# A change to a kernel

A Trainium2 kernel in raw Bass. Each change is traced through the code before it is run; then its result is given, and at the end why.

## The inputs

From the reference program:

~~~python
kernel_name = 'mk_seq_postln_d1_jaxref_r8_3568e0'
~~~

The reference program's inputs, by name, type and shape:

~~~text
L0_attn_x: float32 [2, 1024, 128]
L0_attn_Wq: float32 [128, 128]
L0_attn_bq: float32 [128]
L0_attn_Wk: float32 [128, 128]
L0_attn_bk: float32 [128]
L0_attn_Wv: float32 [128, 128]
L0_attn_bv: float32 [128]
L0_attn_Wo: float32 [128, 128]
L0_attn_bo: float32 [128]
L0_attn_Wpk: float32 [128, 128]
L0_attn_bpk: float32 [128]
L0_attn_Wpq: float32 [128, 128]
L0_attn_bpq: float32 [128]
L0_attn_rel_emb: float32 [128, 128]
L0_ffn_W1: float32 [8, 128, 256]
L0_ffn_b1: float32 [8, 256]
L0_ffn_W3: float32 [8, 128, 256]
L0_ffn_b3: float32 [8, 256]
L0_ffn_W2: float32 [8, 256, 128]
L0_ffn_b2: float32 [8, 128]
L0_ffn_Wg: float32 [128, 8]
L0_ffn_bg: float32 [8]
L0_ffn_Wf: float32 [128, 128]
L0_ffn_bf: float32 [128]
~~~

## The kernel

This version passes the check below. Parts that the changes do not touch are left out, as marked.

~~~python
import concourse.bass as bass
from concourse import mybir
from contextlib import ExitStack
F32 = mybir.dt.float32
BF16 = mybir.dt.bfloat16
F32R = mybir.dt.float32r
ALU = mybir.AluOpType
ACT = mybir.ActivationFunctionType
AX_X = mybir.AxisListType.X
B, T, D = 2, 1024, 128
H, DK = 16, 8
P = 128
NT = T // P
UNITS = B * H
S = 128
# ... lines 16 to 18 left out
QH = 512
SCALE = 1.0 / 24.0 ** 0.5
LOW = -3.0e38
NE, HID = 8, 256
# ... lines 23 to 56 left out
def prologue(nc, a, scr, keep):
    ctx = ExitStack()
    with ctx:
        def sb(name, shape, dt=F32):
            return ctx.enter_context(nc.sbuf_tensor(name, shape, dt))
        def sem(name):
            return ctx.enter_context(nc.semaphore(name))
# ... lines 64 to 85 left out
        ps = [ctx.enter_context(nc.psum_tensor(f"pp{i}", [P, QH], F32)) for i in range(8)]
# ... lines 87 to 134 left out
        def _(pool):
# ... lines 136 to 163 left out
            for half, bound in ((0, HALF), (1, HALF + S)):
                m = keep["pmask"][half * HALF:(half + 1) * HALF, :]
                nc.gpsimd.affine_select(out=m, in_=m, compare_op=ALU.is_ge, fill=0.0,
                                        base=bound - 1 - half * HALF, pattern=[[-1, S]],
                                        channel_multiplier=-1).then_inc(masks, 1)
                pool.wait_ge(masks, 10 + half)
# ... lines 170 to 194 left out
        def _(pe):
            pe.wait_ge(ident_ready, 1)
            step = 0
            def bank():
                if step >= 8:
                    pe.wait_ge(copied, step - 7)
                return ps[step % 8]
# ... lines 202 to 218 left out
            def project(bb):
                nonlocal step
                for which in range(2):
                    for g in (2 * bb, 2 * bb + 1):
                        o = bank()
                        nc.tensor.matmul(o[:], wT[:, which, :], xT[:, g * QH:(g + 1) * QH], start=True, stop=True)\
# ... lines 225 to 235 left out
            for g in range(2):
                o = bank()
                for bb in range(B):
                    for which in range(2):
                        r0 = 4 * H * bb + 2 * H * which
                        last = nc.tensor.matmul(o[r0:r0 + 2 * H, :], ends[:, which, :],
                                                qk[:, which, bb * T + g * QH:bb * T + (g + 1) * QH],
# ... lines 243 to 258 left out
        def _(act):
            copies = [0]
            def evacuate(step):
                act.wait_ge(pe_bank, step + 1)
                o = ps[step % 8]
                if step < 4:
                    nc.scalar.activation(xT[:, step * QH:(step + 1) * QH], o[:], ACT.Copy).then_inc(copied, 1)
# ... lines 266 to 275 left out
                elif step < FAR_AT:
                    bb, i = (0, step - QK0) if step < POS else (1, step - QK1)
                    which, g = i // 2, 2 * bb + i % 2
                    nc.scalar.activation(qk[:, which, g * QH:(g + 1) * QH], o[:], ACT.Identity,
                                         bias=bias[:, which:which + 1]).then_inc(copied, 1)
                else:
                    g = step - FAR_AT
                    nc.scalar.activation(far[:, g * QH:(g + 1) * QH], o[:], ACT.Copy).then_inc(copied, 1)
# ... lines 284 to 315 left out
        def _(v):
# ... lines 317 to 321 left out
            def rest_parts(src, rem, out, done):
                step(nc.vector.tensor_tensor(rem, src, out[0], ALU.subtract))
                step(nc.vector.tensor_copy(out[1], rem))
                nc.vector.tensor_tensor(out[2], rem, out[1], ALU.subtract).then_inc(done, 1)
            def rest_of(c):
# ... lines 327 to 329 left out
                nc.vector.tensor_tensor(rest[:, c % 3, :], chunk_src(*CHUNKS[c]), chunk_part(*CHUNKS[c], 0),
                                        ALU.subtract).then_inc(rest_done, 1)
            def third(c):
                v.wait_ge(rest_done, c + 1)
                v.wait_ge(second_part, c + 1)
                nc.vector.tensor_tensor(chunk_part(*CHUNKS[c], 2), rest[:, c % 3, :], chunk_part(*CHUNKS[c], 1),
                                        ALU.subtract).then_inc(split, 1)
# ... lines 337 to 345 left out
            nc.vector.tensor_scalar(posrel[:, 0:S], pos[:, 0, :], pos[:, 0, 0:1], None, ALU.subtract)
            nc.vector.tensor_scalar(posrel[:, S:S + 1], pos[:, 1, 1:2], pos[:, 1, 0:1], None, ALU.subtract)
            step(nc.vector.tensor_scalar(posrel[:, S + 1:2 * S], pos[:, 1, 1:S], pos[:, 1, 0:1], None, ALU.subtract))
            for which, col, at in ((0, 0, 0), (0, S - 1, H), (1, 0, 0), (1, 1, H)):
                last = nc.vector.tensor_scalar(ends[:, which, at:at + H], hmask[:], pos[:, which, col:col + 1],
                                               None, ALU.mult)
# ... lines 352 to 363 left out
            for g in range(4):
                v.wait_ge(pe_bank, V_AT + g + 1)
                nc.vector.tensor_tensor(keep["v"][:, 4 * g:4 * g + 4, :],
                                        ps[(V_AT + g) % 8][:].rearrange("p (t d) -> p t d", d=D),
                                        bv_row[:].unsqueeze(1).to_broadcast([P, 4, D]), ALU.add).then_inc(v_done, 1)
def inverse_root(nc, step, work, var, out, done, part):
# ... lines 370 to 372 left out
    if part == 0:
        step(nc.vector.tensor_scalar(t1, var, EPS, None, ALU.add))
        step(nc.vector.tensor_scalar(t2.bitcast(I32), t1.bitcast(I32), 1, None, ALU.arith_shift_right))
        step(nc.vector.tensor_scalar(y.bitcast(I32), t2.bitcast(I32), -1, 0x5f3759df, ALU.mult, ALU.add))
    if part > 0:
        step(nc.vector.tensor_tensor(t2, y, y, ALU.mult))
        step(nc.vector.scalar_tensor_tensor(out=t2, in0=t2, scalar=-0.5, in1=t1, op0=ALU.mult, op1=ALU.mult))
        if part < 3:
            step(nc.vector.scalar_tensor_tensor(out=y, in0=t2, scalar=1.5, in1=y, op0=ALU.add, op1=ALU.mult))
        else:
            nc.vector.scalar_tensor_tensor(out=out, in0=t2, scalar=1.5, in1=y, op0=ALU.add, op1=ALU.mult).then_inc(done, 1)
def gate_part(nc, step, t, b, part, done):
    tiles = slice(b * NT, (b + 1) * NT)
# ... lines 386 to 389 left out
    if part == 0:
        step(nc.vector.tensor_reduce(gmax, logit, AX_X, ALU.max))
        nc.vector.tensor_tensor(logit, logit, gmax.unsqueeze(2).to_broadcast([P, NT, NE]), ALU.subtract).then_inc(done, 1)
    if part == 1:
        step(nc.vector.tensor_reduce(gmax, gate, AX_X, ALU.add))
        step(nc.vector.reciprocal(gmax, gmax))
        step(nc.vector.tensor_tensor(gate, gate, gmax.unsqueeze(2).to_broadcast([P, NT, NE]), ALU.mult))
# ... lines 397 to 400 left out
    if part == 4:
        lat = t["later"][:].rearrange("p e f -> p (e f)").unsqueeze(1).to_broadcast([P, NT, NE * NE])
        step(nc.vector.tensor_tensor(fl(t["ties"]), fl(t["ties"]), lat, ALU.mult))
    if part == 5:
        step(nc.vector.tensor_tensor(fl(t["beats"]), fl(t["beats"]), fl(t["ties"]), ALU.add))
    if part == 6:
        step(nc.vector.tensor_reduce(t["rank"][:], t["beats"][:], AX_X, ALU.add))
    if part == 7:
        rank = t["rank"][:]
        step(nc.vector.tensor_scalar(rank, rank, 1.5, None, ALU.is_lt))
        nc.vector.tensor_tensor(t["gwx"][:, b].rearrange("p e t -> p t e"), gate, rank, ALU.mult).then_inc(done, 1)
# ... lines 412 to 419 left out
def attention(nc, a, scr, keep):
    ctx = ExitStack()
    with ctx:
        def sb(name, shape, dt=F32):
            return ctx.enter_context(nc.sbuf_tensor(name, shape, dt))
        def sem(name):
            return ctx.enter_context(nc.semaphore(name))
# ... lines 427 to 445 left out
        pvs = [sb(f"pvs{i}", [P, QH]) for i in range(2)]
# ... lines 447 to 450 left out
        tps = [ctx.enter_context(nc.psum_tensor(f"tps{i}", [P, QH], F32)) for i in range(2)]
        pv = ctx.enter_context(nc.psum_tensor("pv", [P, QH], F32))
        misc = ctx.enter_context(nc.psum_tensor("misc", [P, QH], F32))
# ... lines 454 to 473 left out
        def natural_pieces(t):
# ... lines 475 to 477 left out
            for at, c0, c1, side in ((0, lo, edge, 0), (edge - lo, edge, hi, 1), (hi - lo, 0, lo, 0), (hi, hi, T, 1)):
                while c1 > c0:
                    n = min(c1 - c0, QH - at % QH)
                    if pieces and at % QH and pieces[-1][2:] == (c0, side):
# ... lines 482 to 504 left out
        mv, stats, rstd = keep["mv"], keep["stats"], keep["rstd"]
# ... lines 506 to 525 left out
        def _(sp):
# ... lines 527 to 588 left out
            sp.dma_start(keep["wf"][:], a["L0_ffn_Wf"]).then_inc(keep["wf_in"], 16)
        @block.gpsimd
        def _(pool):
# ... lines 592 to 611 left out
            def add_bias(b, done):
                x = keep["xb"][:, b * NT:(b + 1) * NT, :]
                nc.gpsimd.tensor_tensor(x, x, keep["bo_row"][:].unsqueeze(1).to_broadcast([P, NT, D]), ALU.add)\
# ... lines 615 to 620 left out
            for s in slots():
# ... lines 622 to 624 left out
                if NORM_AT <= s < NORM_AT + 2:
                    g = s - NORM_AT
                    pool.wait_ge(b0_inv, 1)
                    for i in range(4 * g, 4 * g + 4):
                        nc.gpsimd.tensor_scalar(keep["xb"][:, i, :], keep["xb"][:, i, :], mv[:, i, 0:1], rstd[:, i:i + 1],
                                                ALU.subtract, ALU.mult).then_inc(b0_norm, 1)
                if LOW_AT <= s < LOW_AT + 2:
                    g = s - LOW_AT
                    tiles = slice(4 * g, 4 * g + 4)
                    pool.wait_ge(p_done, len(PROJ_AT))
                    pool.wait_ge(p_copied, 4)
                    nc.gpsimd.tensor_tensor(x_lo[:, tiles, :], keep["ctx"][:, tiles, :], x_hi[:, tiles, :], ALU.subtract)\
                        .then_inc(keep["lo0_done"], 1)
                if s == BIAS_AT:
# ... lines 639 to 641 left out
                    nc.gpsimd.tensor_tensor(x, x, keep["bf"][:].unsqueeze(1).to_broadcast([P, NT, D]), ALU.add)\
                        .then_inc(keep["x1_bf0"], 1)
                if not unit(u):
                    if unit(s):
                        set_v(s)
                    if s == UNITS:
# ... lines 648 to 651 left out
                        for n, (w, hi, lo) in enumerate(((w3, w3_hi, w3_lo), (w1, w1_hi, w1_lo))):
                            pool.wait_ge(keep["w_hi_done"], n + 1)
                            nc.gpsimd.tensor_tensor(lo, w, hi, ALU.subtract).then_inc(keep["w_lo_done"], 1)
                    continue
                r = raw[u % 2]
                for kind in range(2):
# ... lines 658 to 665 left out
                    for t in range(NT):
                        last = nc.gpsimd.tensor_scalar(fix[:, t, :], mask[:], r[:, kind, t, col:col + 1], 0.0,
                                                       ALU.mult, ALU.add)
                    last.then_inc(fix_done, 1)
                    pool.wait_ge(fix_done, rel_count(u, kind))
                    nc.gpsimd.tensor_tensor(r[:, kind], r[:, kind], fix[:], ALU.subtract).then_inc(rel_done, 1)
        @block.tensor
        def _(pe):
            def natural(u, t):
# ... lines 675 to 692 left out
                for at, c0, c1, side in natural_pieces(t):
                    nc.tensor.matmul(o[:, at:at + c1 - c0], q[0:M_ROW, t * P:(t + 1) * P], k[0:M_ROW, side, c0:c1],
                                     start=at // QH not in started, stop=False, skip_group_check=True)
                    started.add(at // QH)
                c, x = t * P - lo, HALF + t // 2 * 2 * S + HALF
                nc.tensor.matmul(o[:, c:c + P], pk[:, t % 2, x:x + P], ident[:],
                                 start=False, stop=True, is_transpose=True, skip_group_check=True)
                x = (t + 1) // 2 * 2 * S
                ends = pk[:, (t + 1) % 2, x:x + 2 * HALF]
                if 0 < t < NT - 1:
                    both = o[:, HALF:HALF + 2 * 3 * HALF].rearrange("p (a c) -> p a c", a=2)[:, :, 0:HALF]
                    last = nc.tensor.matmul(both, ends, swap[:],
                                            start=False, stop=True, is_transpose=True, skip_group_check=True)
                else:
                    c = P if t == 0 else 0
                    last = nc.tensor.matmul(o[:, c:c + P], ends, ident[:],
                                            start=False, stop=True, is_transpose=True, skip_group_check=True)
                last.then_inc(nat_done, 1)
            def transposed(u, n):
                kt, half = n // 2, n % 2
# ... lines 713 to 722 left out
                h0, h1 = half * QH, (half + 1) * QH
                first, last = True, None
                n0, n1 = max(h0, (kt - 1) * P), min(h1, (kt + 2) * P)
                for side, c0, c1 in ((1, h0, min(h1, (kt - 1) * P)), (0, max(h0, (kt + 2) * P), h1)):
                    if c1 > c0:
                        last = nc.tensor.matmul(o[:, c0 - h0:c1 - h0], k[0:T_ROWS, side, kt * P:(kt + 1) * P],
                                                q[0:T_ROWS, c0:c1], start=first, stop=False, skip_group_check=True)
                        first = False
                if n1 > n0:
                    for qt, x0 in ((kt - 1, 2 * P), (kt, P), (kt + 1, 0)):
                        c = qt * P
                        if h0 <= c < h1 and 0 <= qt < NT:
                            last = nc.tensor.matmul(o[:, c - h0:c - h0 + P], G[:, qt, x0:x0 + P],
                                                    ident[:], start=first, stop=True,
                                                    is_transpose=True, skip_group_check=True)
                            first = False
                last.then_inc(t_done, 1)
            for s in slots():
                for t in range(NT):
# ... lines 742 to 783 left out
                    if t in RAW_AT and unit(s + 2):
                        u, r = s + 2, RAW_AT[t]
                        kind, half = r // 2, r % 2
# ... lines 787 to 796 left out
                        for i in range(4):
                            tt = 4 * half + i
# ... lines 799 to 826 left out
        def _(act):
            for s in slots():
                for t in range(NT):
# ... lines 830 to 862 left out
                    if t in RAW_AT and unit(s + 2):
                        u, r = s + 2, RAW_AT[t]
                        kind, half = r // 2, r % 2
# ... lines 866 to 869 left out
                        nc.scalar.activation(raw[u % 2][:, kind, 4 * half:4 * half + 4, :].rearrange("p t s -> p (t s)"),
# ... lines 871 to 882 left out
        def _(v):
# ... lines 884 to 886 left out
            for kind, (mask, col) in enumerate(((keep["cmask"], S - 1), (keep["pmask"], 0))):
# ... lines 888 to 891 left out
                for t in range(NT):
                    last = nc.vector.tensor_scalar(tmp[:, t, :], mask[:], r[:, kind, t, col:col + 1], None, ALU.mult)
                last.then_inc(fix_early, 1)
                v.wait_ge(fix_early, kind + 1)
                nc.vector.tensor_tensor(r[:, kind], r[:, kind], tmp, ALU.subtract).then_inc(rel_early, 1)
# ... lines 897 to 906 left out
            def finish(u):
                v.wait_ge(finT_done, u + 1)
                nc.vector.tensor_reduce(csum[:].rearrange("p (h t) n -> p h t n", h=2),
                                        misc[:].rearrange("p (t r h n) -> p h t n r", t=4, r=2, h=2)[:, :, :, 0:DK + 1, :],
                                        AX_X, ALU.add).then_inc(fin_step, 1)
# ... lines 912 to 915 left out
                nc.vector.tensor_tensor(keep["ctx"][:, b * NT:(b + 1) * NT, h * DK:(h + 1) * DK],
                                        csum[:, :, 0:DK], crec[:].unsqueeze(2).to_broadcast([P, NT, DK]),
                                        ALU.mult).then_inc(fin_done, 1)
            for s in slots():
                for t in range(NT):
                    if unit(s):
# ... lines 922 to 931 left out
                        x1 = x0 + hi - lo
                        nc.vector.tensor_tensor_reduce(out=near[u % 2][:, t, x0:x1], in0=nat[t % 2][:, 0:hi - lo],
                                                       in1=skew[u % 2][:, t, x0:x1], scale=1.0, scalar=LOW,
                                                       op0=ALU.add, op1=ALU.max,
# ... lines 936 to 939 left out
                    if s - 1 in PROJ_AT and PROJ_AT[s - 1][0] == "project" and 2 <= t < 6:
# ... lines 941 to 943 left out
                        nc.vector.bn_stats(stats[:, i, :], keep["xb"][:, i, :]).then_inc(b0_stat, 1)
                        if t == 5:
                            v.wait_ge(b0_stat, 4 * g + 4)
                            for i in range(4 * g, 4 * g + 4):
                                last = nc.vector.bn_aggr(mv[:, i, :], stats[:, i, :])
# ... lines 949 to 968 left out
                    if t in SUB_AT and unit(s - 1):
# ... lines 970 to 972 left out
                        for i in SUB_AT[t]:
                            lo, hi = near_cols(i)
                            g = near[u % 2][:, i, lo - (i - 1) * P:hi - (i - 1) * P]
                            nc.vector.tensor_scalar(g, g, m_hat[:, i:i + 1], None, ALU.add).then_inc(sub_done, 1)
                if unit(s):
# ... lines 978 to 985 left out
                    with nc.allow_low_precision(reason="second part of the maximum"):
                        nc.vector.tensor_reduce(mparts[:, 1, :], mx[:], AX_X, ALU.add, negate=True).then_inc(m_done, 1)
# ... lines 988 to 990 left out
                    nc.vector.tensor_reduce(m_hat[:], mparts[:, 0:2, :].rearrange("p a t -> p t a"), AX_X, ALU.add).then_inc(m_hat_done, 1)
                if s in PROJ_AT and PROJ_AT[s][0] == "project":
# ... lines 993 to 996 left out
                    nc.vector.tensor_tensor(x, misc[:], x, ALU.add).then_inc(p_read, 1)
                if s in PROJ_AT and PROJ_AT[s][0] == "gates":
                    v.wait_ge(p_done, len(PROJ_AT))
                    nc.vector.tensor_tensor(keep["logit"][:, 0:NT, :], misc[:, 0:NT * NE].rearrange("p (t e) -> p t e", e=NE),
                                            keep["bg"][:].unsqueeze(1).to_broadcast([P, NT, NE]), ALU.add)\
                        .then_inc(p_read, 1)
def ffn(nc, a, scr, keep, out):
    ctx = ExitStack()
    NTOK = B * NT
    GROUPS = NTOK // 4
    PAIRS = 3
    with ctx:
        def sb(name, shape, dt=F32):
            return ctx.enter_context(nc.sbuf_tensor(name, shape, dt))
        def sem(name):
            return ctx.enter_context(nc.semaphore(name))
# ... lines 1013 to 1015 left out
        w2 = keep["v"][:].rearrange("p (e c) o -> p e c o", c=2)
        w2_hi, w2_lo = (sb(n, [P, NE, 2, D], F32R) for n in ("w2_hi", "w2_lo"))
        b1, b3, wg, bg = (keep[n] for n in ("b1", "b3", "wg", "bg"))
        wf, bf, b2rep = keep["wf"], keep["bf"], keep["b2rep"]
        nmr = sb("nmr", [P, NTOK])
        tile_mask = sb("tile_mask", [NT * NE, NT])
        b2diag = sb("b2diag", [NT * NE, NT, D])
        xT = sb("xT2", [P, NT, P])
        y = keep["raw"][0][:].rearrange("p a t s -> p (a t) s")
        acc = keep["raw"][1][:].rearrange("p a t s -> p (a t s)").rearrange("p (g q) -> p g q", g=GROUPS)
        x1 = keep["xb"]
        stats, mv, rstd, logit, epsc = (keep[n] for n in ("stats", "mv", "rstd", "logit", "epsc"))
        gates = dict((n, keep[n]) for n in ("logit", "gate", "gmax", "rank", "gwx", "later"))
        pairs = keep["ctx"][:, 0:NT, :].rearrange("p t d -> p (t d)").rearrange("p (a t e f) -> p a t e f", a=2, t=NT, e=NE)
        gates["beats"], gates["ties"] = pairs[:, 0], pairs[:, 1]
        gate, gwx = keep["gate"], keep["gwx"]
        gwT = [sb(f"gwT{b}", [NT * NE, P]) for b in range(B)]
        h3b = [sb(f"h3b{i}", [P, QH]) for i in range(2)]
        hg = [sb(f"hg{i}", [P, 2, QH]) for i in range(2)]
        hf = [sb(f"hf{i}", [P, 2, QH]) for i in range(2)]
        h_hi, h_lo = (sb(n, [P, PAIRS, 2, QH], F32R) for n in ("h_hi", "h_lo"))
        gated = [sb(f"gated{i}", [P, QH]) for i in range(2)]
        weight = keep["probs"]
# ... lines 1039 to 1045 stand in the diff
        b2_in, wf_in, tm = keep["b2_in"], keep["wf_in"], sem("tm")
        ctxT, ctxT_c, proj, yadd = sem("ctxT"), sem("ctxT_c"), sem("proj"), sem("yadd")
        dv, rs, rt, rr, x1_done, x1_bf = (sem(n) for n in ("dv", "rs", "rt", "rr", "x1_done", "x1_bf"))
        st_done, x_lo_rest = sem("st_done"), sem("x_lo_rest")
        x1T, x1T_c, lg, lgc = sem("x1T"), sem("x1T_c"), sem("lg"), sem("lgc")
        glog, gexp, gwd, gwTd, gwTc, bd = (sem(n) for n in ("glog", "gexp", "gwd", "gwTd", "gwTc", "bd"))
        g_out = sem("g_out")
# ... lines 1053 to 1059 stand in the diff
        units = [(g, e, c) for g in range(GROUPS) for e in range(NE) for c in range(2)]
        PER_GROUP = 2 * NE
        LAST = len(units) - 1
        DOWN_LAG = 5
        entries = []
        for g in range(GROUPS):
            for e in (0, 1, 2, 3, 4, NE, 5, 6, 7):
                entries.append((g, e, PER_GROUP * g + (14 if e == NE else 2 * e + DOWN_LAG)))
        ENTRY = {(g, e): k for k, (g, e, _) in enumerate(entries)}
        def freed(k):
            g, e, _ = entries[k]
            at = k - (NE + 1) * g
            if e == NE:
                return added, NE * g + at
            return mixed, NE * g + at + 1 - (at > 5)
        def adds(k):
            return NE * (k // (NE + 1)) + k % (NE + 1)
        def wait_high(eng, n):
            if n // 2 < LAST // 2:
                eng.wait_ge(hid, n // 2 + 1)
            else:
                eng.wait_ge(last_hi, n % 2 + 1)
        def reused(eng, pair):
            if pair >= PAIRS:
                g, e, _ = units[2 * (pair - PAIRS)]
                eng.wait_ge(down, ENTRY[g, e] + 1)
        HALF_G = GROUPS // B
# ... lines 1087 to 1098 left out
        def group(halves, g):
            i = 4 * (g % HALF_G)
            return halves[g // HALF_G][:, i:i + 4, :]
        def tile1(g, i):
            return 4 * (g - HALF_G) + i
        @block.sync
        def _(sp):
            w2v = a["L0_ffn_W2"].rearrange("e (c p) o -> p e c o", p=P)
            for i in range(2):
                part = slice(i * NE // 2, (i + 1) * NE // 2)
                sp.dma_start(w2[:, part], w2v[:, part]).then_inc(w2_in[i], 16)
            def weights(g):
                half = g % HALF_G
                if g >= HALF_G:
                    sp.wait_ge(mixed, NE * (g - HALF_G + 1))
                for e0, e1, done in ((0, 2, g_first[half]), (2, NE, g_rest[half])):
                    src = bass.AP(scr["gates"], ((g // HALF_G) * NE + e0) * NT * P + 4 * half * P,
                                  [[0, P], [NT * P, e1 - e0], [1, QH]])
                    sp.dma_start(weight[:, NE * half + e0:NE * half + e1, :], src).then_inc(done, 16)
            def gates_out(b):
                sp.wait_ge(gwTc, b + 1)
                sp.dma_start(scr["gates"][b], gwT[b][:]).then_inc(g_out, 16)
                sp.wait_ge(g_out, 16 * (b + 1))
            gates_out(0)
            weights(0)
            weights(1)
            gates_out(1)
            weights(2)
            weights(3)
            ov = out.rearrange("b (t p) d -> p (b t) d", p=P)
            for g in range(GROUPS):
                if g < HALF_G:
                    sp.wait_ge(od_act, 4 * g + 4)
                elif g == HALF_G:
                    sp.wait_ge(od_pool, 4)
                else:
                    sp.wait_ge(od_last, 4)
                sp.dma_start(ov[:, 4 * g:4 * g + 4, :], y[:, 4 * g:4 * g + 4, :]).then_inc(stored, 16)
            sp.wait_ge(stored, 16 * GROUPS)
        @block.gpsimd
# ... lines 1139 to 1148 stand in the diff
            pool.wait_ge(b2_in, 16 * NE)
            pool.wait_ge(tm, 1)
# ... lines 1151 to 1157 stand in the diff
                    pool.wait_ge(x1T_c, g - HALF_G + 1)
                    i = tile1(g, 0)
                    nc.gpsimd.tensor_tensor(group(x_lo, g), xT[:, i:i + 4, :], group(x_hi, g), ALU.subtract).then_inc(x_lo_rest, 1)
                if m == BIAS_M:
                    pool.wait_ge(x1T, GROUPS - HALF_G)
                if BIAS_M <= m < BIAS_M + NT:
                    i = NT + m - BIAS_M
                    nc.gpsimd.tensor_tensor(x1[:, i, :], x1[:, i, :], bf[:], ALU.add).then_inc(x1_bf, 1)
            pool.wait_ge(rr2, 1)
            for i in range(NT, NT + 4):
                nc.gpsimd.tensor_scalar(y[:, i, :], y[:, i, :], mv[:, i, 0:1], rstd[:, i:i + 1],
                                        ALU.subtract, ALU.mult).then_inc(od_pool, 1)
        @block.tensor
        def _(pe):
            def transposes(g, src, done):
                for i in range(4):
                    last = nc.tensor.transpose(ps[SIDE][:, i * P:(i + 1) * P], src[:, 4 * g + i, :], ident[:])
                last.then_inc(done, 1)
            def project(g):
                pe.wait_ge(ctxT_c, g - HALF_G + 1)
                for i in range(4):
                    last = nc.tensor.matmul(ps[SIDE][:, i * P:(i + 1) * P], xT[:, tile1(g, i), :], keep["woT"][:],
                                            start=True, stop=True)
                last.then_inc(proj, 1)
            def down_entry(k):
                g, e, _ = entries[k]
                if k >= 2:
                    pe.wait_ge(*freed(k - 2))
                o = ps[DOWN[k % 2]]
                if e == NE:
                    pe.wait_ge(bd, NT)
                    for i in range(4):
                        last = nc.tensor.matmul(o[:, i * P:(i + 1) * P], b2diag[:, 4 * (g % HALF_G) + i, :],
                                                gwT[g // HALF_G][:], start=True, stop=True)
                else:
                    pe.wait_ge(w2_hi_done, e // (NE // 2) + 1)
                    pe.wait_ge(w2_lo_done, e // (NE // 2) + 1)
                    pair = NE * g + e
                    hi, lo = h_hi[:, pair % PAIRS], h_lo[:, pair % PAIRS]
                    for c in range(2):
                        wait_high(pe, 2 * pair + c)
# ... lines 1199 to 1208 stand in the diff
                pe.wait_ge(added, NE * (g + 1))
                pe.wait_ge(wf_in, 16)
                for i in range(4):
                    last = nc.tensor.matmul(ps[bank][:, i * P:(i + 1) * P], acc[:, g, i * P:(i + 1) * P], wf[:],
                                            start=True, stop=True)
                last.then_inc(fin, 1)
            k = 0
            pe.wait_ge(keep["w_hi_done"], 2)
            pe.wait_ge(keep["w_lo_done"], 2)
            pe.wait_ge(keep["lo0_done"], 2)
            for n, (g, e, c) in enumerate(units):
                if n % PER_GROUP == 0 and g >= HALF_G:
                    pe.wait_ge(x1T_c, g - HALF_G + 1)
                    pe.wait_ge(x_lo_rest, g - HALF_G + 1)
                if n in GWT_AT:
                    b = GWT_AT[n]
                    if b == 0:
                        pe.wait_ge(keep["gw0_done"], 1)
                    else:
                        pe.wait_ge(gwd, 1)
                        pe.wait_ge(lgc, 1)
                    nc.tensor.transpose(ps[SIDE][0:NT * NE, 0:P], gwx[:, b].rearrange("p e t -> p (e t)"), ident[:])\
                        .then_inc(gwTd, 1)
                x_h, x_l = group(x_hi, g), group(x_lo, g)
                for j, w_h, w_l in ((2 * n, w3_hi, w3_lo), (2 * n + 1, w1_hi, w1_lo)):
                    if j >= UP:
                        if (j - UP) % 2 == 0:
                            pe.wait_ge(h3c, (j - UP) // 2 + 1)
                        else:
                            pe.wait_ge(hgd, (j - UP) // 2 + 1)
                    o, cols = ps[j % UP], slice(c * P, (c + 1) * P)
                    nc.tensor.matmul(o[:], w_h[:, e, cols], x_h, start=True, stop=False)
                    nc.tensor.matmul(o[:], w_l[:, e, cols], x_h, start=False, stop=False)
                    nc.tensor.matmul(o[:], w_h[:, e, cols], x_l, start=False, stop=True).then_inc(up, 1)
                if n in CONTEXT_AT:
                    g2 = CONTEXT_AT[n]
                    if g2 == HALF_G:
# ... lines 1246 to 1249 left out
                if n in PROJECT_AT:
                    g2 = PROJECT_AT[n]
                    if g2 == HALF_G:
# ... lines 1253 to 1256 left out
                if n in TOKENS_AT:
                    g2 = TOKENS_AT[n]
                    pe.wait_ge(x1_done, 4 * (g2 - HALF_G) + 4)
                    if g2 == HALF_G:
                        pe.wait_ge(yadd, 2)
                    else:
                        pe.wait_ge(x1T_c, 1)
                    transposes(g2, x1, x1T)
                if n == GATES_AT:
                    pe.wait_ge(x1T_c, 2)
                    pe.wait_ge(w_gate, 32)
                    for i in range(NT):
                        last = nc.tensor.matmul(ps[SIDE][:, i * NE:(i + 1) * NE], xT[:, i, :], wg[:], start=True, stop=True)
                    last.then_inc(lg, 1)
                while k < len(entries) and entries[k][2] == n:
                    if entries[k][1] == NE:
                        pe.wait_ge(gwTc, entries[k][0] // HALF_G + 1)
                    down_entry(k)
                    k += 1
                if n in FINAL_AT:
                    g2 = FINAL_AT[n]
                    if g2 == 0:
                        pe.wait_ge(gwTc, 2)
                    else:
                        pe.wait_ge(fy, g2)
# ... lines 1282 to 1288 stand in the diff
                return x.rearrange("p t d -> p (t d)")
            def silu_high(pair):
                act.wait_ge(hgd, 2 * pair + 2)
                reused(act, pair)
                nc.scalar.activation(h_hi[:, pair % PAIRS], hg[pair % 2][:], ACT.Silu).then_inc(hid, 1)
            def silu_full(pair):
                if pair >= 2:
                    act.wait_ge(lod, 2 * (pair - 1))
                nc.scalar.activation(hf[pair % 2][:], hg[pair % 2][:], ACT.Silu).then_inc(hfd, 1)
            def silu_last(c):
                pair = LAST // 2
                act.wait_ge(hgd, 2 * pair + c + 1)
                if c == 0:
                    reused(act, pair)
                nc.scalar.activation(h_hi[:, pair % PAIRS, c, :], hg[pair % 2][:, c, :], ACT.Silu).then_inc(last_hi, 1)
                if c == 0:
                    act.wait_ge(lod, 2 * (pair - 1))
                nc.scalar.activation(hf[pair % 2][:, c, :], hg[pair % 2][:, c, :], ACT.Silu).then_inc(last_f, 1)
            nc.scalar.activation(warm[:], epsc[:], ACT.Silu)
            act.wait_ge(b_up, 32)
            for n, (g, e, c) in enumerate(units):
                if n in GWT_AT:
                    b = GWT_AT[n]
                    act.wait_ge(gwTd, b + 1)
                    nc.scalar.activation(gwT[b][:], ps[SIDE][0:NT * NE, 0:P], ACT.Copy).then_inc(gwTc, 1)
                act.wait_ge(up, 2 * n + 1)
                if n >= 2:
                    act.wait_ge(hgd, n - 1)
                nc.scalar.activation(h3b[n % 2][:], ps[2 * n % UP][:], ACT.Identity, bias=b3[:, e, c:c + 1])\
                    .then_inc(h3c, 1)
                if n in CONTEXT_AT:
                    g2 = CONTEXT_AT[n]
                    act.wait_ge(ctxT, g2 - HALF_G + 1)
                    i = tile1(g2, 0)
                    nc.scalar.activation(flat(xT[:, i:i + 4, :]), ps[SIDE][:], ACT.Copy).then_inc(ctxT_c, 1)
                if n in TOKENS_AT:
                    g2 = TOKENS_AT[n]
                    act.wait_ge(x1T, g2 - HALF_G + 1)
                    i = tile1(g2, 0)
                    nc.scalar.activation(flat(group(x_hi, g2)), ps[SIDE][:], ACT.Copy)
                    nc.scalar.activation(flat(xT[:, i:i + 4, :]), ps[SIDE][:], ACT.Copy).then_inc(x1T_c, 1)
# ... lines 1330 to 1333 left out
                if n == ROOT_AT:
                    act.wait_ge(rs, 2)
                    nc.scalar.activation(rstd[:, NT:NTOK], mv[:, NT:NTOK, 1], ACT.Sqrt, bias=epsc[:]).then_inc(rt, 1)
                if n == NORM_AT:
                    act.wait_ge(rr, 1)
                if NORM_AT <= n < NORM_AT + 4:
                    for i in range(NT + 2 * (n - NORM_AT), NT + 2 * (n - NORM_AT) + 2):
                        nc.scalar.activation(x1[:, i, :], y[:, i, :], ACT.Identity, bias=nmr[:, i:i + 1],
                                             scale=rstd[:, i:i + 1]).then_inc(x1_done, 1)
                if n == GATES_AT + 2:
                    act.wait_ge(glog, 1)
                    nc.scalar.activation(gate[:, NT:NTOK, :], logit[:, NT:NTOK, :], ACT.Exp).then_inc(gexp, 1)
                if n == LAST:
# ... lines 1347 to 1349 left out
            act.wait_ge(rs2, GROUPS - 1)
            i = NTOK - 4
# ... lines 1352 to 1356 left out
            act.wait_ge(rs2, GROUPS)
            nc.scalar.activation(rstd[:, i:NTOK], mv[:, i:NTOK, 1], ACT.Sqrt, bias=epsc[:]).then_inc(rt2, 1)
        @block.vector
        def _(v):
# ... lines 1361 to 1365 left out
            def stats_of(g):
                for i in range(4 * g, 4 * g + 4):
                    nc.vector.bn_stats(stats[:, i, :], y[:, i, :]).then_inc(st_done, 1)
            def means_of(g, count, done):
                v.wait_ge(st_done, count)
                for i in range(4 * g, 4 * g + 4):
                    last = nc.vector.bn_aggr(mv[:, i, :], stats[:, i, :])
                last.then_inc(done, 1)
            def residual(g):
                v.wait_ge(proj, g - HALF_G + 1)
                nc.vector.tensor_tensor(y[:, 4 * g:4 * g + 4, :].rearrange("p t d -> p (t d)"), ps[SIDE][:],
                                        keep["xb"][:, 4 * g:4 * g + 4, :].rearrange("p t d -> p (t d)"),
                                        ALU.add).then_inc(yadd, 1)
            def output(g, bank):
                v.wait_ge(fin, g + 1)
                if g == 0:
                    v.wait_ge(keep["x1_bf0"], 1)
                if g == HALF_G:
                    v.wait_ge(x1_bf, NT)
                nc.vector.tensor_tensor(y[:, 4 * g:4 * g + 4, :].rearrange("p t d -> p (t d)"), ps[bank][:],
                                        x1[:, 4 * g:4 * g + 4, :].rearrange("p t d -> p (t d)"), ALU.add).then_inc(fy, 1)
            def weigh(k):
                g, e, _ = entries[k]
                v.wait_ge(down, k + 1)
                if e == NE:
                    return
                half, use = g % HALF_G, g // HALF_G + 1
                v.wait_ge(g_first[half] if e < 2 else g_rest[half], 16 * use)
                if k >= 2 and adds(k - 2):
                    v.wait_ge(added, adds(k - 2))
                dst = acc[:, g, :] if e == 0 else gated[k % 2][:]
                nc.vector.tensor_tensor(dst, ps[DOWN[k % 2]][:], weight[:, NE * half + e, :], ALU.mult).then_inc(mixed, 1)
            def accumulate(k):
                g, e, _ = entries[k]
                if e == 0:
                    return
                if adds(k - 1) > NE * g:
                    v.wait_ge(added, adds(k - 1))
                if e != NE:
                    v.wait_ge(*freed(k))
                part = ps[DOWN[k % 2]] if e == NE else gated[k % 2]
                nc.vector.tensor_tensor(acc[:, g, :], part[:], acc[:, g, :], ALU.add).then_inc(added, 1)
            def inverses(tiles, done):
                step(nc.vector.reciprocal(rstd[:, tiles], rstd[:, tiles]))
                nc.vector.scalar_tensor_tensor(out=nmr[:, tiles], in0=mv[:, tiles, 0], scalar=-1.0, in1=rstd[:, tiles],
                                               op0=ALU.mult, op1=ALU.mult).then_inc(done, 1)
            nc.vector.tensor_reduce(tile_mask[:], ident[0:NT * NE, 0:NT * NE].rearrange("p (e t) -> p t e", e=NE),
                                    AX_X, ALU.add).then_inc(tm, 1)
            k = added_up = 0
            for n, (g, e, c) in enumerate(units):
                v.wait_ge(h3c, n + 1)
                v.wait_ge(up, 2 * n + 2)
                if n >= 4:
                    v.wait_ge(hid, n // 2 - 1)
                    v.wait_ge(hfd, n // 2 - 1)
                nc.vector.scalar_tensor_tensor(out=hg[n // 2 % 2][:, c, :], in0=ps[(2 * n + 1) % UP][:], scalar=b1[:, e, c:c + 1],
                                               in1=h3b[n % 2][:], op0=ALU.add, op1=ALU.mult).then_inc(hgd, 1)
                if n < 4:
                    half = slice((n % 2) * NE // 2, (n % 2 + 1) * NE // 2)
                    if n < 2:
                        v.wait_ge(w2_in[n], 16)
                        nc.vector.tensor_copy(w2_hi[:, half], w2[:, half]).then_inc(w2_hi_done, 1)
                    else:
                        v.wait_ge(w2_hi_done, n - 1)
                        nc.vector.tensor_tensor(w2_lo[:, half], w2[:, half], w2_hi[:, half], ALU.subtract).then_inc(w2_lo_done, 1)
                if k < len(entries) and entries[k][2] + 1 == n:
                    weigh(k)
                    k += 1
                if added_up < len(entries) and entries[added_up][2] + 2 == n:
                    accumulate(added_up)
                    added_up += 1
                if n in RESIDUAL_AT:
                    residual(RESIDUAL_AT[n])
                if n in STATS_AT:
                    v.wait_ge(yadd, STATS_AT[n] - HALF_G + 1)
                    stats_of(STATS_AT[n])
                if n in MEANS_AT:
                    means_of(MEANS_AT[n], 4 * (MEANS_AT[n] - HALF_G + 1), rs)
                if n == ROOT_AT + 1:
                    v.wait_ge(rt, 1)
                    inverses(slice(NT, NTOK), rr)
                if n == GATES_AT + 1:
                    v.wait_ge(lg, 1)
                    nc.vector.tensor_tensor(logit[:, NT:NTOK, :], ps[SIDE][:, 0:NT * NE].rearrange("p (t e) -> p t e", e=NE),
                                            bg[:].unsqueeze(1).to_broadcast([P, NT, NE]), ALU.add).then_inc(lgc, 1)
                    v.wait_ge(lgc, 1)
                if n in GATE_PARTS:
                    if GATE_PARTS[n] == 1:
                        v.wait_ge(gexp, 1)
                    gate_part(nc, step, gates, 1, GATE_PARTS[n], glog if GATE_PARTS[n] == 0 else gwd)
                if n in OUT_AT:
                    output(OUT_AT[n], SIDE)
                if n in OUT_STATS_AT:
                    v.wait_ge(fy, OUT_STATS_AT[n] + 1)
# ... lines 1460 to 1481 stand in the diff
            step(nc.vector.reciprocal(rstd[:, i:NTOK], rstd[:, i:NTOK]))
            for i in range(NTOK - 4, NTOK):
                nc.vector.tensor_scalar(y[:, i, :], y[:, i, :], mv[:, i, 0:1], rstd[:, i:i + 1],
                                        ALU.subtract, ALU.mult).then_inc(od_last, 1)
NAMES = ["L0_attn_x", "L0_attn_Wq", "L0_attn_bq", "L0_attn_Wk", "L0_attn_bk", "L0_attn_Wv", "L0_attn_bv",
         "L0_attn_Wo", "L0_attn_bo", "L0_attn_Wpk", "L0_attn_bpk", "L0_attn_Wpq", "L0_attn_bpq", "L0_attn_rel_emb",
         "L0_ffn_W1", "L0_ffn_b1", "L0_ffn_W3", "L0_ffn_b3", "L0_ffn_W2", "L0_ffn_b2", "L0_ffn_Wg", "L0_ffn_bg",
         "L0_ffn_Wf", "L0_ffn_bf"]
def build(nc, a, out):
    scr = {
        "qparts": nc.dram_tensor("qparts", [UNITS, 3, DK, T], BF16, kind="Internal"),
        "kparts": nc.dram_tensor("kparts", [UNITS, 3, DK, T], BF16, kind="Internal"),
        "far": nc.dram_tensor("far_rows", [P, 3, T], BF16, kind="Internal"),
        "tab": nc.dram_tensor("pos_parts", [3, P, 2 * S], BF16, kind="Internal"),
        "gates": nc.dram_tensor("gates_by_expert", [B, NT * NE, P], F32, kind="Internal"),
        "ring": nc.dram_tensor("skew_ring", [2, 2, NT * P, 2 * S], F32, kind="Internal"),
    }
    ctx = ExitStack()
    with ctx:
        keep = {}
        for name, shape, dt in (("ident", [P, P], F32), ("swap", [P, P], F32), ("identb", [P, P], BF16), ("cmask", [P, S], F32),
                                ("pmask", [P, S], F32), ("woT", [P, P], F32), ("bo_row", [P, D], F32),
# ... lines 1504 to 1507 left out
        keep["probs"] = ctx.enter_context(nc.sbuf_tensor("probs", [P, 16, QH], F32))
        keep["tab"] = ctx.enter_context(nc.sbuf_tensor("tab", [P, 2, H, S], BF16))
        keep["rawqk"] = ctx.enter_context(nc.sbuf_tensor("rawqk", [P, 4, T], BF16))
        keep["raw"] = [ctx.enter_context(nc.sbuf_tensor(f"raw{i}", [P, 2, NT, S], F32)) for i in range(2)]
# ... lines 1512 to 1515 left out
        NTOK = B * NT
        for name, shape in (("stats", [P, NTOK, 6]), ("mv", [P, NTOK, 2]), ("rstd", [P, NTOK]), ("epsc", [P, 1]),
                            ("logit", [P, NTOK, NE]), ("gate", [P, NTOK, NE]), ("gmax", [P, NTOK]),
                            ("wf", [P, D]), ("bf", [P, D]), ("b2rep", [NT * NE, D]),
# ... lines 1520 to 1552 left out
~~~

## The check

Each version is built for the chip and then run in the instruction-level simulator with its race detector on. The run must end, and the outputs must be finite and agree with the reference within bounds. A version can fail by a data race, a semaphore race, a deadlock, NaN or inf, wrong values, a read of memory that it has not written, or a refusal by the build. The simulator fills memory that was never written with NaN and refuses most reads of bytes that still belong to an earlier tile.

## Change 1, to the kernel above

~~~diff
--- before.py
+++ after.py
@@ -1039,7 +1039,7 @@
         warm = sb("warm", [P, 1])
         ps = [ctx.enter_context(nc.psum_tensor(f"pf{i}", [P, QH], F32)) for i in range(8)]
         UP = 5
-        DOWN, SIDE = (5, 6), 7
+        DOWN, SIDE, LAST_BANKS = (5, 6), 7, (0, 3)
         w_gate, b_up = keep["w_gate"], keep["b_up"]
         w2_in = [sem(f"w2_in{i}") for i in range(2)]
         w2_hi_done, w2_lo_done = sem("w2_hi_done"), sem("w2_lo_done")
@@ -1053,7 +1053,7 @@
         g_first, g_rest = ([sem(f"{n}{i}") for i in range(2)] for n in ("g_first", "g_rest"))
         up, h3c, hgd, hfd = (sem(n) for n in ("up", "h3c", "hgd", "hfd"))
         hid, lod, last_hi, last_f, lo_last = (sem(n) for n in ("hid", "lod", "last_hi", "last_f", "lo_last"))
-        down, mixed, added = sem("down"), sem("mixed"), sem("added")
+        down, mixed, added, last_w = sem("down"), sem("mixed"), sem("added"), sem("last_w")
         fin, fy, rs2, rt2, rr2 = (sem(n) for n in ("fin", "fy", "rs2", "rt2", "rr2"))
         od_act, od_pool, od_last, stored = (sem(n) for n in ("od_act", "od_pool", "od_last", "stored"))
         block = ctx.enter_context(nc.Block())
@@ -1139,10 +1139,7 @@
         def _(pool):
             def low(n):
                 wait_high(pool, n)
-                if n // 2 < LAST // 2:
-                    pool.wait_ge(hfd, n // 2 + 1)
-                else:
-                    pool.wait_ge(last_f, 1)
+                pool.wait_ge(hfd, n // 2 + 1)
                 pair, c = n // 2, n % 2
                 nc.gpsimd.tensor_tensor(h_lo[:, pair % PAIRS, c, :], hf[pair % 2][:, c, :], h_hi[:, pair % PAIRS, c, :],
                                         ALU.subtract).then_inc(lod, 1)
@@ -1151,7 +1148,7 @@
             for i in range(NT):
                 nc.gpsimd.tensor_scalar(b2diag[:, i, :], b2rep[:], tile_mask[:, i:i + 1], 0.0, ALU.mult, ALU.add)\
                     .then_inc(bd, 1)
-            for m in range(LAST):
+            for m in range(LAST - 1):
                 low(m)
                 if m in LOW_M:
                     g = LOW_M[m]
@@ -1199,10 +1196,10 @@
                         nc.tensor.matmul(o[:], w2_hi[:, e, c, :], hi[:, c, :], start=c == 0, stop=False)
                         nc.tensor.matmul(o[:], w2_lo[:, e, c, :], hi[:, c, :], start=False, stop=False)
                     for c in range(2):
-                        if 2 * pair + c < LAST:
+                        if pair < LAST // 2:
                             pe.wait_ge(lod, 2 * pair + c + 1)
                         else:
-                            pe.wait_ge(lo_last, 1)
+                            pe.wait_ge(lo_last, c + 1)
                         last = nc.tensor.matmul(o[:], w2_hi[:, e, c, :], lo[:, c, :], start=False, stop=c == 1)
                 last.then_inc(down, 1)
             def final(g, bank):
@@ -1282,7 +1279,19 @@
                     final(g2, SIDE)
             for rest in range(k, len(entries)):
                 down_entry(rest)
-            final(GROUPS - 1, 1)
+            g = GROUPS - 1
+            pe.wait_ge(added, NE * GROUPS - 1)
+            pe.wait_ge(hgd, LAST)
+            for i in range(4):
+                nc.tensor.matmul(ps[LAST_BANKS[i // 2]][:, i * P:(i + 1) * P], acc[:, g, i * P:(i + 1) * P], wf[:],
+                                 start=i % 2 == 0, stop=False, skip_group_check=True)
+            last_part = gated[(len(entries) - 1) % 2]
+            for i in range(4):
+                pe.wait_ge(last_w, i // 2 + 1)
+                last = nc.tensor.matmul(ps[LAST_BANKS[i // 2]][:, i * P:(i + 1) * P], last_part[:, i * P:(i + 1) * P], wf[:],
+                                        start=False, stop=True, skip_group_check=True)
+                if i % 2 == 1:
+                    last.then_inc(fin, 1)
         @block.scalar
         def _(act):
             def flat(x):
@@ -1460,22 +1469,34 @@
                     stats_of(OUT_STATS_AT[n])
                 if n in OUT_MEANS_AT:
                     means_of(OUT_MEANS_AT[n], NT + 4 * (OUT_MEANS_AT[n] + 1), rs2)
-            for j in range(added_up, len(entries) - 1):
-                if j >= k:
-                    weigh(j)
-                accumulate(j)
-            pair = LAST // 2
-            v.wait_ge(last_hi, 2)
-            v.wait_ge(last_f, 2)
-            nc.vector.tensor_tensor(h_lo[:, pair % PAIRS, 1, :], hf[pair % 2][:, 1, :], h_hi[:, pair % PAIRS, 1, :], ALU.subtract)\
-                .then_inc(lo_last, 1)
+            pair, end = LAST // 2, len(entries)
+            accumulate(end - 4)
+            weigh(end - 3)
+            for c in range(2):
+                v.wait_ge(last_hi, c + 1)
+                v.wait_ge(last_f, c + 1)
+                nc.vector.tensor_tensor(h_lo[:, pair % PAIRS, c, :], hf[pair % 2][:, c, :], h_hi[:, pair % PAIRS, c, :],
+                                        ALU.subtract).then_inc(lo_last, 1)
+            accumulate(end - 3)
+            weigh(end - 2)
+            accumulate(end - 2)
+            v.wait_ge(down, end)
+            v.wait_ge(added, adds(end - 3))
+            for half in range(2):
+                cols = slice(half * QH // 2, (half + 1) * QH // 2)
+                nc.vector.tensor_tensor(gated[(end - 1) % 2][:, cols], ps[DOWN[(end - 1) % 2]][:, cols],
+                                        weight[:, NE * ((GROUPS - 1) % HALF_G) + NE - 1, cols], ALU.mult).then_inc(last_w, 1)
             v.wait_ge(rt2, 1)
             inverses(slice(0, NTOK - 4), rr2)
-            weigh(len(entries) - 1)
-            accumulate(len(entries) - 1)
-            output(GROUPS - 1, 1)
-            v.wait_ge(fy, GROUPS)
-            stats_of(GROUPS - 1)
+            for half in range(2):
+                i = NTOK - 4 + 2 * half
+                v.wait_ge(fin, GROUPS + half)
+                nc.vector.tensor_tensor(y[:, i:i + 2, :].rearrange("p t d -> p (t d)"),
+                                        ps[LAST_BANKS[half]][:, half * QH // 2:(half + 1) * QH // 2],
+                                        x1[:, i:i + 2, :].rearrange("p t d -> p (t d)"), ALU.add).then_inc(fy, 1)
+                v.wait_ge(fy, GROUPS + half)
+                for j in (i, i + 1):
+                    nc.vector.bn_stats(stats[:, j, :], y[:, j, :]).then_inc(st_done, 1)
             means_of(GROUPS - 1, NT + 4 * GROUPS, rs2)
             v.wait_ge(rt2, 2)
             i = NTOK - 4
~~~

### Trace

1. The diff, hunk by hunk.
 - `LAST_BANKS = (0, 3)` names banks pf0 and pf3. The semaphore `last_w` is added.
 - Pool: `low` loses its `last_f` branch, and the loop runs over `range(LAST - 1)`.
 - PE `down_entry`: `lod` is waited on for `pair < LAST // 2`, else `lo_last` at `c + 1`.
 - PE tail: `final(GROUPS - 1, 1)` becomes four matmuls from `acc` and four from `gated[1]` into two banks, with two `fin` increments.
 - DVE tail: the loop is unrolled, `h_lo` of the last pair is made in both halves, and the last weigh is split with `last_w`. The last accumulate goes. The output comes in halves with `fy` and `bn_stats`.

2. Constants. NTOK=16, GROUPS=4, HALF_G=2, 64 units, LAST=63, last pair 31. There are 36 entries. Group 3 has k=27..35 for e=0,1,2,3,4,NE,5,6,7 at n=53,55,57,59,61,62,63,65,67. PE issues through k=33 inside the loop and 34, 35 in `rest`. On DVE, weigh fires at entry+1: k=31 at n=62, k=32 at n=63. Accumulate fires at entry+2: k=31 at n=63. After the loop the next weigh is 33 and the next accumulate is 32.

3. Does the unrolled DVE tail skip or repeat an entry? `accumulate(end - 4)` is 32, then `weigh(33)`, `accumulate(33)`, `weigh(34)`, `accumulate(34)`. The old loop ran j=32,33,34 in the same sequence. Only the `h_lo` work is interleaved.

4. Counts. adds(31)=28, adds(32)=29, adds(33)=30, adds(34)=31. `added` therefore ends at 31, and PE waits for `NE * GROUPS - 1` = 31. `mixed` ends at 31 instead of 32. Its largest waits are freed(34)=31 in accumulate(34) and freed(33)=30 for PE entry 35; SP waits for 8 and 16. The in-loop `final` calls wait for `added` 8, 16 and 24, so nothing printed still needs 32.

5. Pool now stops at m=61. `hfd` is waited up to 31, one per pair 0..30. `lod` ends at 62. PE pair 30 needs 61 and 62. ACT `silu_last(0)` needs `2 * (pair - 1)` = 60, which also frees both halves of hf[1] (pair 29, m=58,59). Could m=62 have carried a side job? The values of `LOW_M` and `BIAS_M` are left out. PE needs `x_lo_rest` 2 at n=48, and the old low(62) needed ACT's n=63 work, so `LOW_M` cannot hold 62. A bias job at m=62 would block output(2) on `x1_bf`, unless that output came at n=62 or 63. No printed line shows such a placement.

6. Last pair's `h_lo`, slot 31%3=1, previously pair 28 (k=31). May DVE overwrite half 0 while PE still reads pair 28? `silu_last(0)` calls `reused`, which waits for `down` 32 before `last_hi` rises, and DVE waits for `last_hi` at c+1. DVE also passed `down` 32 in weigh(31). The old Pool write of pair 28 precedes PE's read through `lod`. DVE's two increments give `lo_last` 1 and 2, and PE waits for 1 then 2. The operands have the same kinds as the previous DVE half.

7. Deadlock walk.
 - DVE accumulate(32) needs `added` 28, and `down` 33 was already waited on in weigh(32).
 - weigh(33) needs `down` 34. PE entry 33 needs mixed 29 (weigh 31), `hid` 30 and `lod` 60, none of which needs the DVE tail.
 - The `h_lo` ops need `last_hi`/`last_f` 1 and 2. ACT needs `hgd` 63 and 64, both issued in the loop. The calls at lines 1347 to 1349 are left out, but the old DVE tail already waited for both semaphores at 2.
 - weigh(34) needs `down` 35. PE entry 34 needs `added` 29, met by accumulate(32), and `lod` 62 from Pool.
 - DVE then waits for `down` 36. PE entry 35 needs mixed 30 and `lo_last` 2, both earlier on DVE.
 - `rt2` 1 comes from ACT after `rs2` 3, which the in-loop means give. No cycle appears.

8. Last weigh. It writes gated[1] from ps[6] and weight slot 8+7=15. The last reader of gated[1] is accumulate(33), and DVE waits for `added` adds(33)=30. The missing `g_rest` wait was already made on DVE at weigh(33) and weigh(34), `g_rest[1]` at 32. Half 0 writes columns 0:256, read by PE i=0,1 after `last_w` 1. Half 1 writes 256:512, read by i=2,3 after 2.

9. Banks 0 and 3. Who read them last? j=125 is bank 0 (unit 62, second product, read by DVE at `hgd` 63). j=123 is bank 3 (unit 61, `hgd` 62). `pe.wait_ge(hgd, LAST)` waits for 63 and covers both. Unit 63 uses j=126, 127, banks 1 and 2. Older ACT reads of bank 0 (j=120) were waited on through `h3c` before j=125.

10. Accumulation bits. i=0 starts bank 0 and clears the whole bank's bits. i=1 has start=False in columns 128:256, finds clear bits and overwrites. i=2 and i=3 do the same in bank 3 at 256:384 and 384:512. The `last_part` matmuls find set bits and add. The Trainium skill's PSUM page gives exactly this: `first_mm` clears the bank by quadrant, and later disjoint columns overwrite. No second start lands between a partial sum and its addition. By linearity, acc·wf + last_part·wf equals the old result.

11. Output. `fin` is 3 after groups 0..2, then 4 after i=1 and 5 after i=3; DVE waits for 4 and 5. TensorE matmuls complete in program order (the skill's TensorE page), so the increment on i=1 covers i=0. DVE reads bank 0 while PE may write bank 3, which are different banks. The columns 0:256 and 256:512 match tiles 12,13 and 14,15. `fy` goes to 4 and 5, each waited on before the `bn_stats` of its half. `x1_bf` 8 was waited on at output(2).

12. Tail counts. `st_done` is 8 for the residual tiles plus 16 for the outputs = 24, and `means_of` waits for NT+16=24. `rs2` reaches 4 and `od_last` 4. Could the hidden ACT lines 1352 to 1356 need an altered count? They sit between `rs2` 3 and `rs2` 4, and `rr2` still rises once. Moving `inverses` behind the `last_w` ops only delays it, as ACT and Pool hold nothing that those ops need.

13. One semaphore is added against the 256 on the core, of which some are reserved. The total cannot be formed from the printed lines. No SBUF or PSUM tensor is added.

14. Weighing. The riskiest access is PE's reuse of banks 0 and 3 with one start per bank. It is closed by `pe.wait_ge(hgd, LAST)` and `start=i % 2 == 0`. The next riskiest is the overwrite of gated[1], closed by `v.wait_ge(added, adds(end - 3))`. No printed line gives a fault, so the forecast is a pass, with small doubt left for the hidden schedule constants.

Verdict before the run: it passes the check (chance of passing: 92 in 100).

### Result

The version passed the check. It also gave the right result on a Trainium2 chip.

## Why change 1 passed

A near version failed with a data race:

~~~text
PsumBankConflict: PSUM bank conflict (core 0): DVE READ(pf0) and the earlier PE WRITE(pf0) both use PSUM bank 0, partitions 0-31, and nothing orders them: the earlier instruction is PE instruction #4784 and engine DVE is only synchronized with PE instructions through #4782.
Prior Instruction I-14081 :  PE Matmult wait:S[last_w]>=2 out=[dt.float32@pf0_set+384:[[512, 128], [1, 128]]] in=[dt.float32@wf_set:[[128, 128], [1, 128]], dt.float32@gated1_set+384:[[512, 128], [1, 128]]] start_tensor_calc=False stop_tensor_calc=True tile_size=(128, 128) tile_position=(0, 0)  update:S[fin]++1
[cut]
~~~

From that version to this one:

~~~diff
--- before.py
+++ after.py
@@ -1040,5 +1040,5 @@
         ps = [ctx.enter_context(nc.psum_tensor(f"pf{i}", [P, QH], F32)) for i in range(8)]
         UP = 5
-        DOWN, SIDE = (5, 6), 7
+        DOWN, SIDE, LAST_BANKS = (5, 6), 7, (0, 3)
         w_gate, b_up = keep["w_gate"], keep["b_up"]
         w2_in = [sem(f"w2_in{i}") for i in range(2)]
@@ -1284,10 +1284,10 @@
             pe.wait_ge(hgd, LAST)
             for i in range(4):
-                nc.tensor.matmul(ps[0][:, i * P:(i + 1) * P], acc[:, g, i * P:(i + 1) * P], wf[:],
-                                 start=True, stop=False, skip_group_check=True)
+                nc.tensor.matmul(ps[LAST_BANKS[i // 2]][:, i * P:(i + 1) * P], acc[:, g, i * P:(i + 1) * P], wf[:],
+                                 start=i % 2 == 0, stop=False, skip_group_check=True)
             last_part = gated[(len(entries) - 1) % 2]
             for i in range(4):
                 pe.wait_ge(last_w, i // 2 + 1)
-                last = nc.tensor.matmul(ps[0][:, i * P:(i + 1) * P], last_part[:, i * P:(i + 1) * P], wf[:],
+                last = nc.tensor.matmul(ps[LAST_BANKS[i // 2]][:, i * P:(i + 1) * P], last_part[:, i * P:(i + 1) * P], wf[:],
                                         start=False, stop=True, skip_group_check=True)
                 if i % 2 == 1:
@@ -1493,5 +1493,5 @@
                 v.wait_ge(fin, GROUPS + half)
                 nc.vector.tensor_tensor(y[:, i:i + 2, :].rearrange("p t d -> p (t d)"),
-                                        ps[0][:, half * QH // 2:(half + 1) * QH // 2],
+                                        ps[LAST_BANKS[half]][:, half * QH // 2:(half + 1) * QH // 2],
                                         x1[:, i:i + 2, :].rearrange("p t d -> p (t d)"), ALU.add).then_inc(fy, 1)
                 v.wait_ge(fy, GROUPS + half)
~~~

The easiest break is the split hand-off at the end. DVE reads the first half after `v.wait_ge(fin, GROUPS + half)` with value 4, while PE may still run the i=2 and i=3 matmuls. `ps[LAST_BANKS[i // 2]]` puts those in bank 3 and i=0, 1 in bank 0. DVE's first read touches only `ps[LAST_BANKS[0]]`, and its second waits for `fin` 5.

The near version kept all four column blocks in `ps[0]`. Its message shows this pair: a PE write at `pf0_set+384` (i=3) waiting for `last_w` 2, against a DVE read of pf0 synchronized only through #4782, likely i=1, whose increment made `fin` 4. The columns are disjoint, but the bank is shared. The deciding rule, stated by the message and the Trainium skill's PSUM page, is that two engines must be ordered per bank and quadrant, not per address.

The near version also had `start=True` on all four `acc` matmuls. By the skill's PSUM page each clears the bits of the whole bank, so the later `last_part` matmuls would overwrite the first three blocks instead of adding (a separate effect). `start=i % 2 == 0` gives one clear per bank, before anything there must accumulate.

Reuse of both banks is covered by `pe.wait_ge(hgd, LAST)`: 63 covers the reads of j=125 (63) and j=123 (62).

The trace in hindsight. The forecast was right. Step 11 decided it: DVE reads bank 0 while PE may write bank 3, with `fin` 4 and 5. Step 10 closed the accumulation bits and step 9 the reuse of the banks. The recount agrees: 36 entries, `added` and `mixed` both ending at 31, `lod` at 62, `st_done` at 24. Step 5 rested on the unprinted `LOW_M` and `BIAS_M`, and on an unprinted place for the `silu_last` calls; steps 7 and 12 rested on left-out ACT lines. Step 13 could form no semaphore total. The pass settles those doubts for the build and the simulator, and the right result on the chip shows the run ends there too.

To carry over. When a PSUM result is handed over in parts while TensorE still writes the rest, check that each part has its own bank or its own quadrants, not merely its own columns, and that each bank and quadrant gets one `start` before its partial sums.
